# A change to a kernel

A Trainium2 kernel in raw Bass. Each change is traced through the code before it is run; then its result is given, and at the end why.

## The inputs

The reference program's inputs, by name, type and shape:

~~~text
x: float32 [8, 128, 128]
ctx_1024: float32 [8, 77, 128]
L0_attn_Q: float32 [64, 128, 16]
L0_attn_K: float32 [64, 128, 16]
L0_attn_V: float32 [64, 128, 16]
L0_attn_W: float32 [128, 64, 16]
L0_xattn_Wk: float32 [128, 128]
L0_xattn_Wv: float32 [128, 128]
L0_xattn_bv: float32 [128]
L0_xattn_Wq: float32 [128, 128]
L0_xattn_bq: float32 [128]
L0_xattn_Wo: float32 [128, 128]
L0_xattn_bo: float32 [128]
L0_ffn_gate_w: float32 [8, 128]
L0_ffn_wi_gate: float32 [8, 512, 128]
L0_ffn_wi_up: float32 [8, 512, 128]
L0_ffn_wo: float32 [8, 128, 512]
~~~

## The kernel

This version passes the check below. Parts that the changes do not touch are left out, as marked.

~~~python
from contextlib import ExitStack
import concourse.bass as bass
from concourse import mybir
F32 = mybir.dt.float32
F32R = mybir.dt.float32r
BF16 = mybir.dt.bfloat16
I32 = mybir.dt.int32
U32 = mybir.dt.uint32
ALU = mybir.AluOpType
ACT = mybir.ActivationFunctionType
AX_X = mybir.AxisListType.X
def decoder_layer(nc, x, ctxT, q_w, k_w, v_w, w_w, wkT, wvT, bv, wq, bq, woT, bo, gate_wT,
                  wgT, wuT, wdT, out):
    B, T, D = x.shape
    H = 2 * q_w.shape[1]
    DQ = q_w.shape[0] // 2
    DV = v_w.shape[1] // H
    S2 = ctxT.shape[1] // B
    E, F = wgT.shape[1:]
    N = B * T
    CAP = max(int(N / E * 1.25), 1)
    SLOTS = 2 * CAP
    P = 128
    assert T == P and D == P and 2 * DV == P and 2 * DQ == P
    GH = 4
    NG = H // GH
    G = B * NG
    NP = H // 2
    FC = F // P
    REST = SLOTS - 2 * P
    NT = 3
    TILES = [(0, P), (P, P), (2 * P, REST)]
    assert 0 < REST <= P
    ROW = D + 2
    EPS = 1e-5
    BIG = 1e30
    A_SCALE = -(DQ / D) / DQ
    Z_SCALE = (DV / D) ** 0.5 * (D / DV) ** 0.5 / H
    X_SCALE = -float(D) ** -0.5
    HALF = B * S2 // 2
    NV = 2
    VC = H * DV // NV
    TH = 2
    NJ = H // TH
    NTP = B // 2 * NJ
    TR = NJ + 2
    WR = 4
    LEAD = NG + 2
    disp = nc.dram_tensor("dispatched_rows", [E * SLOTS + 2 * B * P, ROW], F32).ap()
    acc = nc.dram_tensor("accumulated_out", [N + NT * P, D], F32).ap()
    with ExitStack() as ctx:
        def sb(name, shape, dt=F32):
            return ctx.enter_context(nc.sbuf_tensor(name, shape, dt))
        def sem(name):
            return ctx.enter_context(nc.semaphore(name))
        x2 = sb("x2", [P, B, D])
        bv_sb = sb("bv_sb", [P, 1])
        bq_sb = sb("bq_sb", [P, 1])
# ... lines 59 to 63 left out
        ident = sb("ident", [P, P])
        before = sb("before", [P, P], BF16)
# ... lines 66 to 79 left out
        rstd = sb("rstd", [P, 2])
# ... lines 81 to 99 left out
        with ExitStack() as attention_phase:
            def sb1(name, shape, dt=F32):
                return attention_phase.enter_context(nc.sbuf_tensor(name, shape, dt))
            with ExitStack() as weight_phase:
                def sb0(name, shape, dt=F32):
                    return weight_phase.enter_context(nc.sbuf_tensor(name, shape, dt))
# ... lines 106 to 153 left out
        eo = sb("eo", [P, 2, NT, D])
        ps = ctx.enter_context(nc.psum_tensor("ps", [P, 8, 512], F32))
        PROJ, SC, PT, YB, MB = [0, 1], [2, 3], 4, 5, [6, 7]
        GATE, UP, DT, OT, OUT_B = [0, 1], [2, 3], 4, 5, [6, 7]
        names = """qk_in vw_in ctx_in small_in gate_in consts_ok blank_ok blank_out
        mv1_ok rstd1_ok xn_ok xnT_ps xnT_hi_ok xnT_ok xnT_lo_ok A_ps A_hi_ok A_ok vw_hi_ok vw_lo_ok
        proj_ps proj_ok s_ps min_ok exp_ok sinv_ok pn_ok pt_ps pt_ok y_ps y_ok
        bq_ok wq_ok gw_ps gw_ok diff_ok pre_ps pre_ok vo_ps vo_ok za_ps z_ps x1_ok mv2_ok mv3_ok rstd2_ok rstd3_ok s2_ok x1T_ps
        x1T_ok s2_ps s2min_ok s2inv_ok p2_ok p2T_ps p2T_ok o2_ps x2_ok xn3_ok x2T_ps x2T_ok lg_ps
        top_ok ratio_ok wts_ok oh_ok pf_ps taken_ok slot_ok acc_out dve_step pool_step scattered
        w_hi_ok w_lo_ok dT_ps dT_hi_ok dT_ok g_ps u_ps sg_ok h_ok h_hi_ok h_lo_ok oT_ps oT_ok o_ps eo_ok
        added final""".split()
        S = {n: sem(n) for n in names}
        x_in = [sem(f"x_in{i}") for i in range(B // 2)]
        w_in = [sem(f"w_in{i}") for i in range(2)]
        rows_in = [sem(f"rows_in{e}") for e in range(E)]
        PLACE = dict(za=0, z=2, stat2=3, rstd2=4, tr2=4, x1T=5, sc2=6, min2=7, p2=8, trp2=9,
                     p2T=10, o2=12, stat3=12, rstd3=13, tr3=13, x2T=14, lg=16, choice=16, xn3=17,
                     ratio=18, pf=18, weights=19, slots=20, scatter=21)
        ORDER = dict(pe=["proj", "c0", "scores", "c1", "trp", "c2", "att", "c3"],
                     act=["proj", "c0", "c1", "exps", "c2", "y", "c3"],
                     dve=["c0", "c1", "min", "inv", "pt", "c2", "c3", "hi"],
                     pool=["c0", "norm", "c1", "lo", "c2", "c3"])
        STEPS = range(-2, G + 3 + max(PLACE.values()) // 4)
        def chain_at(n, place, steps):
            at = 4 * n + place
            found = []
            for b in range(B):
                for k in steps:
                    if 4 * (NG * b + NG + 2) + PLACE[k] == at:
                        found.append((b, k))
            return found
        def projections(n):
            uses = [("t", n + LEAD)] if n + LEAD < NTP else []
            b, k = divmod(n + 2, NG)
            if 0 <= b < B and k < NV:
                uses.append(("v", b, k))
            return uses
        USES = [("t", t) for t in range(LEAD - 2)] + [u for n in STEPS for u in projections(n)]
        TURN = {u: i for i, u in enumerate(USES)}
        PRE = {4 * n + p: 4 * (n + 2) + p for n in range(-2, 3) for p in range(4)}
        CHUNKS = 3 * WR
        FIRST_CHUNK = 3
        block = ctx.enter_context(nc.Block())
        @block.sync
        def _(sp):
            for i in range(B // 2):
                sp.dma_start(x_sb[:, 2 * i:2 * i + 2, :], x[2 * i:2 * i + 2].rearrange("b t d -> t b d")) \
                    .then_inc(x_in[i], 16)
                if i == 0:
                    sp.dma_start(kw_sb[:, :, :], k_w).then_inc(S["qk_in"], 16)
                    sp.dma_start(vw_sb[:, :], v_w).then_inc(S["vw_in"], 16)
            sp.dma_start(ww_sb[:, :, :], w_w).then_inc(S["gate_in"], 16)
            sp.dma_start(gw_sb[:, :], gate_wT).then_inc(S["gate_in"], 16)
            def load_expert(e):
                if e >= 2:
                    sp.wait_ge(S["w_hi_ok"], 3 * (e - 1))
                    sp.wait_ge(S["w_lo_ok"], 3 * (e - 1))
                sp.dma_start(w_raw[:, e % 2, 0, :], wgT[:, e, :]).then_inc(w_in[e % 2], 16)
                sp.dma_start(w_raw[:, e % 2, 1, :], wuT[:, e, :]).then_inc(w_in[e % 2], 16)
                sp.dma_start(w_raw[:, e % 2, 2, :], wdT[:, e, :, :].rearrange("p f d -> p (f d)")) \
                    .then_inc(w_in[e % 2], 16)
            load_expert(0)
            load_expert(1)
            sp.wait_ge(S["blank_ok"], 2)
            rows_of = disp[0:E * SLOTS, :].rearrange("(e s) r -> s e r", e=E)
            for i in range(2):
                sp.dma_start(rows_of[i:2 * P:2], blank[:, i, :].unsqueeze(1).to_broadcast([P, E, ROW])).then_inc(S["blank_out"], 16)
            sp.dma_start(rows_of[2 * P:SLOTS],
                         blank[0:REST, 2, :].unsqueeze(1).to_broadcast([REST, E, ROW])).then_inc(S["blank_out"], 16)
            sp.dma_start(acc[N:N + NT * P, :].rearrange("(t p) d -> p t d", p=P), blank[:, :, 0:D]) \
                .then_inc(S["blank_out"], 16)
            for b in range(B):
                if b + 2 < WR + 2:
                    load_expert(b + 2)
                sp.wait_ge(S["x2_ok"], b + 1)
                sp.dma_start(acc[b * T:(b + 1) * T, :], x2[:, b, :]).then_inc(S["acc_out"], 16)
            sp.wait_ge(S["scattered"], 2 * B * 16)
            for e in range(E):
                r = e * SLOTS
                sp.dma_start(dsp[:, e, 0:2, :], disp[r:r + 2 * P, :].rearrange("(p t) r -> p t r", t=2)) \
                    .then_inc(rows_in[e], 16)
                sp.dma_start(dsp[0:REST, e, 2, :], disp[r + 2 * P:r + SLOTS, :]).then_inc(rows_in[e], 16)
            for e in range(WR + 2, E):
                load_expert(e)
            sp.wait_ge(S["added"], 16 * NT * E)
            sp.dma_start(out.rearrange("b t d -> (b t) d"), acc[0:N, :]).then_inc(S["final"], 16)
            sp.wait_ge(S["final"], 16)
        @block.gpsimd
        def _(pool):
            g = nc.gpsimd
            n_link = [0]
            def link(ins):
                n_link[0] += 1
                ins.then_inc(S["pool_step"], 1)
                pool.wait_ge(S["pool_step"], n_link[0])
            g.memset(minus_half[:, :], -0.5)
# ... lines 251 to 253 left out
            link(g.memset(causal[:, :], 0.0))
            g.affine_select(out=causal[:, :], in_=causal[:, :], compare_op=ALU.is_ge, fill=BIG,
                            base=0, pattern=[[-1, P]], channel_multiplier=1).then_inc(S["consts_ok"], 1)
            for i in range(B // 2):
                pool.wait_ge(S["mv1_ok"], i + 1)
                two = rstd1[:, 2 * i:2 * i + 2]
                link(g.tensor_scalar(two, mv1[:, 2 * i:2 * i + 2, 1], EPS, None, ALU.add))
                g.tensor_tensor(two, two, minus_half[:, 0:2], ALU.pow).then_inc(S["rstd1_ok"], 1)
            g.tensor_scalar(centre[:, :], ident[:, :], -1.0 / D, None, ALU.add).then_inc(S["consts_ok"], 1)
            link(g.memset(before[:, :], 1.0))
            g.affine_select(out=before[:, :], in_=before[:, :], compare_op=ALU.is_ge, fill=0.0,
                            base=-1, pattern=[[1, P]], channel_multiplier=-1)
# ... lines 266 to 273 left out
            g.iota(rows[:, :, :, D + 1].bitcast(I32), pattern=[[T, B], [0, 2]], base=0,
                   channel_multiplier=1)
            g.memset(blank[:, :, 0:D + 1], 0.0).then_inc(S["blank_ok"], 1)
            g.iota(blank[:, :, D + 1].bitcast(I32), pattern=[[P, NT]], base=N,
                   channel_multiplier=1).then_inc(S["blank_ok"], 1)
            for i in range(NV):
                pool.wait_ge(S["vw_hi_ok"], i + 1)
                cols = slice(i * VC, (i + 1) * VC)
                g.tensor_tensor(vw_lo[:, cols], vw_sb[:, cols], vw_hi[:, cols].bitcast(F32), ALU.subtract) \
                    .then_inc(S["vw_lo_ok"], 1)
            def split_lo(i):
                e, k = divmod(i, 3)
                pool.wait_ge(S["w_hi_ok"], i + 1)
                g.tensor_tensor(w_lo[:, e % WR, k, :], w_raw[:, e % 2, k, :], w_hi[:, e % WR, k, :].bitcast(F32),
                                ALU.subtract).then_inc(S["w_lo_ok"], 1)
            def rstd_of(k, b):
                pool.wait_ge(S[f"mv{2 + k}_ok"], b + 1)
                if k and b:
                    pool.wait_ge(S["ratio_ok"], b)
                one = rstd[:, k:k + 1]
                link(g.tensor_scalar(one, mv[:, k, 1:2], EPS, None, ALU.add))
                g.tensor_tensor(one, one, minus_half[:, 0:1], ALU.pow).then_inc(S[f"rstd{2 + k}_ok"], 1)
            def chain(n, place):
                for b, k in chain_at(n, place, ("rstd2", "rstd3", "scatter")):
                    if k == "rstd2":
                        rstd_of(0, b)
                    elif k == "rstd3":
                        rstd_of(1, b)
                    else:
                        if b == 0:
                            pool.wait_ge(S["blank_out"], 16 * 4)
                        pool.wait_ge(S["slot_ok"], b + 1)
                        for c in range(2):
                            pool.indirect_dma_start(
                                out=disp, out_offset=bass.IndirectOffsetOnAxis(ap=slot[:, b, c:c + 1], axis=0),
                                in_=rows[:, b, c, :], in_offset=None).then_inc(S["scattered"], 16)
            for n in STEPS:
                for it in ORDER["pool"]:
# ... lines 312 to 336 left out
        @block.scalar
        def _(act):
            a = nc.scalar
            act.dma_start(qw_sb[:, :, :], q_w).then_inc(S["qk_in"], 16)
            act.dma_start(ctxT_sb[:, :], ctxT).then_inc(S["ctx_in"], 16)
            for dst, src in ((wkT_sb, wkT), (wvT_sb, wvT), (wq_sb, wq), (woT_sb, woT),
                             (bv_sb, bv.rearrange("(p a) -> p a", a=1)),
                             (bq_sb, bq.rearrange("(p a) -> p a", a=1)),
                             (bo_bc, bo.rearrange("(a d) -> a d", a=1).to_broadcast([S2, D]))):
                act.dma_start(dst[:, :], src).then_inc(S["small_in"], 16)
            for i in range(NG):
                act.wait_ge(S["A_ps"], i + 1)
                a.activation(A_hi[:, GH * i:GH * i + GH, :], ps[:, SC[i % 2], :], ACT.Copy,
                             scale=A_SCALE).then_inc(S["A_hi_ok"], 1)
            act.wait_ge(S["vw_in"], 16)
            for i in range(NV):
                a.copy(vw_hi[:, i * VC:(i + 1) * VC], vw_sb[:, i * VC:(i + 1) * VC]).then_inc(S["vw_hi_ok"], 1)
            for i in range(B // 2):
                act.wait_ge(S["xnT_ps"], i + 1)
                a.copy(xnT_hi[:, 2 * i:2 * i + 2, :], ps[:, MB[i % 2], 0:2 * T]).then_inc(S["xnT_hi_ok"], 1)
            def copy_projection(u):
                act.wait_ge(S["proj_ps"], TURN[u] + 1)
                src = ps[:, PROJ[TURN[u] % 2], :]
                if u[0] == "t":
                    if u[1] >= TR:
                        p, j = divmod(u[1] - TR, NJ)
                        act.wait_ge(S["s_ps"], NG * (2 * p + 1) + TH * j // GH + 1)
                    dst = tT_sb[:, u[1] % TR, :, :, :]
                else:
                    _, b, i = u
                    if b >= 2:
                        act.wait_ge(S["y_ps"], NG * (b - 1))
                    dst = v_sb[:, b % 2, i * (H // NV):(i + 1) * (H // NV), :]
                a.copy(dst, src).then_inc(S["proj_ok"], 1)
            def copy_y(i):
                b, k = divmod(i, 2)
                act.wait_ge(S["y_ps"], 2 * i + 2)
                if b >= 2:
                    act.wait_ge(S["z_ps"], b - 1)
                a.copy(yT_sb[:, b % 2, 4 * k:4 * k + 4, :], ps[:, YB, :]).then_inc(S["y_ok"], 1)
            def exps(n):
                act.wait_ge(S["min_ok"], n + 1)
                if n >= 3:
                    act.wait_ge(S["pn_ok"], n - 2)
                if n >= 4:
                    act.wait_ge(S["sinv_ok"], n - 3)
                for h in range(GH):
                    last = a.activation(p_sb[:, n % 3, h, :], s_sb[:, n % 2, h, :], ACT.Exp,
                                        bias=smin[:, n % 4, h:h + 1], scale=-1.0,
                                        accum_out=ssum[:, n % 4, h:h + 1])
                last.then_inc(S["exp_ok"], 1)
            def chain(n, place):
                for b, k in chain_at(n, place, ("x1T", "p2", "p2T", "x2T", "ratio")):
                    m = MB[b % 2]
                    if k == "x1T":
                        act.wait_ge(S["x1T_ps"], b + 1)
                        a.copy(x1T[:, :], ps[:, m, 0:T]).then_inc(S["x1T_ok"], 1)
                    elif k == "p2":
                        act.wait_ge(S["s2min_ok"], b + 1)
                        a.activation(p2[:, :], s2_sb[:, :], ACT.Exp, bias=s2min[:, :], scale=-1.0,
                                     accum_out=s2sum[:, :]).then_inc(S["p2_ok"], 1)
                    elif k == "p2T":
                        act.wait_ge(S["p2T_ps"], b + 1)
                        a.copy(p2T[:, :], ps[0:S2, m, 0:T]).then_inc(S["p2T_ok"], 1)
                    elif k == "x2T":
                        act.wait_ge(S["x2T_ps"], b + 1)
                        a.copy(x2T[:, :], ps[:, m, 0:T]).then_inc(S["x2T_ok"], 1)
                    else:
                        act.wait_ge(S["diff_ok"], b + 1)
                        act.wait_ge(S["rstd3_ok"], b + 1)
                        a.activation(ratio[:, :], diff[:, :], ACT.Exp, scale=rstd[:, 1:2]) \
                            .then_inc(S["ratio_ok"], 1)
            for t in range(LEAD - 2):
                copy_projection(("t", t))
            for n in STEPS:
                for it in ORDER["act"]:
                    if it == "proj":
# ... lines 414 to 421 left out
            def dispatch_hi(e):
                act.wait_ge(S["dT_ps"], e + 1)
                if e >= 2:
                    act.wait_ge(S["u_ps"], FC * (e - 1))
                a.copy(dT_hi[:, e % 2, :], ps[:, DT, 0:SLOTS]).then_inc(S["dT_hi_ok"], 1)
            def out_of(e):
                act.wait_ge(S["oT_ps"], e + 1)
                if e:
                    act.wait_ge(S["o_ps"], e)
                a.copy(oT[:, :], ps[:, OT, 0:SLOTS]).then_inc(S["oT_ok"], 1)
            def weigh(e):
                act.wait_ge(S["o_ps"], e + 1)
                if e >= 2:
                    act.wait_ge(S["added"], 16 * NT * (e - 1))
                for i, (t, m) in enumerate(TILES):
                    a.activation(eo[0:m, e % 2, i, :], ps[0:m, OUT_B[e % 2], i * D:(i + 1) * D], ACT.Copy,
                                         scale=dsp[0:m, e, i, D:D + 1]).then_inc(S["eo_ok"], 1)
            dispatch_hi(0)
            for e in range(E):
                for f in range(FC):
# ... lines 442 to 450 left out
                    if e >= 2:
                        act.wait_ge(S["oT_ps"], e - 1)
                    a.copy(hT_hi[:, e % 2, f, :], hT[:, i % 2, :]).then_inc(S["h_hi_ok"], 1)
                    if f == 2 and e:
                        out_of(e - 1)
# ... lines 456 to 460 left out
        def _(dve):
            v = nc.vector
            n_link = [0]
            def link(ins):
                n_link[0] += 1
                ins.then_inc(S["dve_step"], 1)
                dve.wait_ge(S["dve_step"], n_link[0])
            def layer_norm_1(i):
                dve.wait_ge(x_in[i], 16)
                for b in (2 * i, 2 * i + 1):
                    ins = v.bn_stats(stat1[:, b, :], x_sb[:, b, :])
                link(ins)
                for b in (2 * i, 2 * i + 1):
                    last = v.bn_aggr(mv1[:, b, :], stat1[:, b, :])
                last.then_inc(S["mv1_ok"], 1)
            def normed_1(i):
                dve.wait_ge(S["rstd1_ok"], i + 1)
                dve.wait_ge(S["mv1_ok"], i + 1)
                for b in (2 * i, 2 * i + 1):
                    last = v.tensor_scalar(xn[:, b, :], x_sb[:, b, :], mv1[:, b, 0:1], rstd1[:, b:b + 1],
                                           ALU.subtract, ALU.mult)
                last.then_inc(S["xn_ok"], 1)
            def transposed_1(i):
                dve.wait_ge(S["xnT_ps"], i + 1)
                dve.wait_ge(S["xnT_hi_ok"], i + 1)
                src = ps[:, MB[i % 2], 0:2 * T]
                two = xnT_hi[:, 2 * i:2 * i + 2, :].bitcast(F32).rearrange("p b t -> p (b t)")
                v.tensor_tensor(xnT_lo[:, 2 * i:2 * i + 2, :].rearrange("p b t -> p (b t)"), src, two,
                                ALU.subtract).then_inc(S["xnT_lo_ok"], 1)
                v.tensor_copy(xnT[:, 2 * i:2 * i + 2, :].rearrange("p b t -> p (b t)"), src) \
                    .then_inc(S["xnT_ok"], 1)
            def low_A(i):
                dve.wait_ge(S["A_hi_ok"], i + 1)
                v.scalar_tensor_tensor(out=A_lo[:, GH * i:GH * i + GH, :].rearrange("p h d -> p (h d)"),
                                       in0=ps[:, SC[i % 2], :], scalar=A_SCALE,
                                       in1=A_hi[:, GH * i:GH * i + GH, :].bitcast(F32)
                                       .rearrange("p h d -> p (h d)"),
                                       op0=ALU.mult, op1=ALU.subtract).then_inc(S["A_ok"], 1)
            layer_norm_1(0)
            normed_1(0)
            low_A(0)
            layer_norm_1(1)
            low_A(1)
            layer_norm_1(2)
            low_A(2)
            layer_norm_1(3)
            low_A(3)
            for i in range(1, B // 2):
                normed_1(i)
            for i in range(B // 2):
                transposed_1(i)
            def row_min(n):
                dve.wait_ge(S["s_ps"], n + 1)
                if n >= 2:
                    dve.wait_ge(S["exp_ok"], n - 1)
                for h in range(GH):
                    last = v.tensor_tensor_reduce(out=s_sb[:, n % 2, h, :], in0=ps[:, SC[n % 2], h * T:(h + 1) * T],
                                                  in1=causal[:, :], scale=1.0, scalar=3e38,
                                                  op0=ALU.add, op1=ALU.min, accum_out=smin[:, n % 4, h:h + 1])
                last.then_inc(S["min_ok"], 1)
            def inverse(n):
                dve.wait_ge(S["exp_ok"], n + 1)
                if n >= 4:
                    dve.wait_ge(S["pn_ok"], n - 3)
                v.reciprocal(sinv[:, n % 4, :], ssum[:, n % 4, :]).then_inc(S["sinv_ok"], 1)
            def copy_pt(n):
                dve.wait_ge(S["pt_ps"], n + 1)
                if n >= 2:
                    dve.wait_ge(S["y_ps"], n - 1)
                v.tensor_copy(pT_sb[:, n % 2, :, :], ps[:, PT, :]).then_inc(S["pt_ok"], 1)
            def pre_copy(i):
                dve.wait_ge(S["pre_ps"], i + 1)
# ... lines 533 to 541 left out
                else:
                    ins = v.tensor_copy(qbias[:, cols], src)
                ins.then_inc(S["pre_ok"], 1)
            def pre_vo(i):
                dve.wait_ge(S["vo_ps"], i + 1)
                v.tensor_tensor(vo[:, 4 * i:4 * i + 4, :], ps[0:S2, MB[i], :].rearrange("p (b d) -> p b d", b=4),
                                bo_bc[:, :].unsqueeze(1).to_broadcast([S2, 4, D]), ALU.add) \
                    .then_inc(S["vo_ok"], 1)
            def stats(k, src):
                link(v.bn_stats(stat[:, k, :], src))
                v.bn_aggr(mv[:, k, :], stat[:, k, :]).then_inc(S[f"mv{2 + k}_ok"], 1)
            def chain(n, place):
                for b, k in chain_at(n, place, ("stat2", "min2", "trp2", "stat3", "xn3", "choice",
                                                "weights", "slots")):
                    chain_step(b, k)
            def chain_step(b, k):
# ... lines 558 to 626 left out
            def split_hi(i):
                e, k = divmod(i, 3)
                dve.wait_ge(w_in[e % 2], 48 * (e // 2 + 1))
                if e >= WR:
                    dve.wait_ge(S["oT_ps"], e - WR + 1)
                v.tensor_copy(w_hi[:, e % WR, k, :], w_raw[:, e % 2, k, :]).then_inc(S["w_hi_ok"], 1)
# ... lines 633 to 661 left out
            def dispatch_lo(e):
                dve.wait_ge(S["dT_hi_ok"], e + 1)
                v.tensor_tensor(dT_lo[:, e % 2, :], ps[:, DT, 0:SLOTS], dT_hi[:, e % 2, :].bitcast(F32),
                                ALU.subtract).then_inc(S["dT_ok"], 1)
            def hidden_lo(i):
                e, f = divmod(i, FC)
                dve.wait_ge(S["h_hi_ok"], i + 1)
                v.tensor_tensor(hT_lo[:, e % 2, f, :], hT[:, i % 2, :], hT_hi[:, e % 2, f, :].bitcast(F32),
                                ALU.subtract).then_inc(S["h_lo_ok"], 1)
# ... lines 671 to 687 left out
        @block.tensor
        def _(pe):
            mm = nc.tensor.matmul
            pe.wait_ge(S["qk_in"], 32)
            for i in range(NG):
                if i >= 2:
                    pe.wait_ge(S["A_ok"], i - 1)
                for j in range(GH):
                    r, k = divmod(GH * i + j, H // 2)
                    last = mm(ps[:, SC[i % 2], j * D:(j + 1) * D], qw_sb[r * DQ:(r + 1) * DQ, k, :],
                              kw_sb[r * DQ:(r + 1) * DQ, k, :], start=True, stop=True)
                last.then_inc(S["A_ps"], 1)
            def transpose_x(i):
                pe.wait_ge(S["consts_ok"], 1)
                pe.wait_ge(S["xn_ok"], i + 1)
                if i >= 2:
                    pe.wait_ge(S["xnT_ok"], i - 1)
                for j in range(2):
                    last = nc.tensor.transpose(ps[:, MB[i % 2], j * T:(j + 1) * T], xn[:, 2 * i + j, :],
                                               ident[:, :])
                last.then_inc(S["xnT_ps"], 1)
            def split_mm(out_ap, w_hi_ap, w_lo_ap, m_hi_ap, m_lo_ap, start=True, stop=True):
                mm(out_ap, w_hi_ap, m_lo_ap, start=start, stop=False)
                mm(out_ap, w_hi_ap, m_hi_ap, start=False, stop=False)
                return mm(out_ap, w_lo_ap, m_hi_ap, start=False, stop=stop)
            def project(u):
                turn = TURN[u]
                if turn >= 2:
                    pe.wait_ge(S["proj_ok"], turn - 1)
                bank = ps[:, PROJ[turn % 2], :]
                if u[0] == "t":
                    p, j = divmod(u[1], NJ)
                    pe.wait_ge(S["xnT_lo_ok"], p + 1)
                    pe.wait_ge(S["A_ok"], TH * j // GH + 1)
                    for h in range(TH):
                        head = TH * j + h
                        last = split_mm(bank[:, h * 2 * T:(h + 1) * 2 * T], A_hi[:, head, :], A_lo[:, head, :],
                                        xnT_hi[:, 2 * p:2 * p + 2, :].rearrange("p b t -> p (b t)"),
                                        xnT_lo[:, 2 * p:2 * p + 2, :].rearrange("p b t -> p (b t)"))
                else:
                    _, b, i = u
                    pe.wait_ge(S["vw_lo_ok"], i + 1)
                    cols = slice(i * VC, (i + 1) * VC)
                    last = split_mm(bank, xnT_hi[:, b, :], xnT_lo[:, b, :], vw_hi[:, cols], vw_lo[:, cols])
                last.then_inc(S["proj_ps"], 1)
            def scores(n):
                b, g = divmod(n, NG)
                pe.wait_ge(S["proj_ok"], TURN["t", NJ * (b // 2) + GH * (g + 1) // TH - 1] + 1)
                pe.wait_ge(S["xnT_ok"], b // 2 + 1)
                if n >= 2:
                    pe.wait_ge(S["min_ok"], n - 1)
                else:
                    pe.wait_ge(S["A_ok"], NG)
                for j in range(GH):
                    t = NJ * (b // 2) + (GH * g + j) // TH
                    last = mm(ps[:, SC[n % 2], j * T:(j + 1) * T], tT_sb[:, t % TR, j % TH, b % 2, :],
                              xnT[:, b, :], start=True, stop=True)
                last.then_inc(S["s_ps"], 1)
            def transpose_p(n):
                pe.wait_ge(S["pn_ok"], n + 1)
                if n:
                    pe.wait_ge(S["pt_ok"], n)
                for j in range(GH):
                    last = nc.tensor.transpose(ps[:, PT, j * T:(j + 1) * T], pn_sb[:, n % 2, j, :],
                                               ident[:, :])
                last.then_inc(S["pt_ps"], 1)
            def attend(n):
                b, g = divmod(n, NG)
                pe.wait_ge(S["pt_ok"], n + 1)
                pe.wait_ge(S["proj_ok"], TURN["v", b, NV - 1] + 1)
                if n % 2 == 0 and n:
                    pe.wait_ge(S["y_ok"], n // 2)
                for j in range(GH):
                    col = ((n % 2) * 2 + j // 2) * T
                    r = (j % 2) * DV
                    last = mm(ps[r:r + DV, YB, col:col + T], v_sb[:, b % 2, GH * g + j, :],
                              pT_sb[:, n % 2, j, :], start=True, stop=True)
                last.then_inc(S["y_ps"], 1)
            def context(n, place):
                i = PRE.get(4 * n + place, -1)
                k, h = divmod(i, 2)
                if 0 <= i < 8:
                    if i == 0:
                        pe.wait_ge(S["ctx_in"], 16)
                        pe.wait_ge(S["small_in"], 16 * 7)
                        pe.wait_ge(S["xnT_ok"], B // 2)
                    if k == 2:
                        pe.wait_ge(S["pre_ok"], 2)
                        pe.wait_ge(S["wq_ok"], 1)
# ... lines 777 to 781 left out
                    mm(ps[:, MB[h], 0:HALF], w[:, :], src[:, h * HALF:(h + 1) * HALF],
                       start=True, stop=True).then_inc(S["pre_ps"], 1)
                elif 8 <= i < 10:
                    pe.wait_ge(S["pre_ok"], i - 1)
# ... lines 786 to 789 left out
                    last.then_inc(S["vo_ps"], 1)
                elif i == 10:
                    pe.wait_ge(S["vo_ok"], 1)
                    pe.wait_ge(S["consts_ok"], 2)
                    mm(ps[:, MB[0], 0:E], centre[:, :], gw_sb[:, :], start=True, stop=True) \
                        .then_inc(S["gw_ps"], 1)
            def chain(n, place):
                for b, k in chain_at(n, place, ("za", "z", "tr2", "sc2", "trp2", "o2", "tr3", "lg", "pf")):
                    chain_step(b, k)
            def chain_step(b, k):
                m = MB[b % 2]
                if k in ("za", "z"):
                    first = k == "za"
                    pe.wait_ge(S["y_ok"], 2 * b + (1 if first else 2))
                    if first:
                        pe.wait_ge(S["vo_ok"], 2)
                        pe.wait_ge(S["gw_ok"], 1)
                        if b >= 2:
                            pe.wait_ge(S["slot_ok"], b - 1)
                    for p in range(0 if first else NP // 2, NP // 2 if first else NP):
                        last = mm(ps[:, m, 0:D], yT_sb[:, b % 2, p, :], ww_sb[:, p, :],
                                  start=(p == 0), stop=(p == NP - 1))
                    last.then_inc(S["za_ps" if first else "z_ps"], 1)
                elif k == "tr2":
                    pe.wait_ge(S["x1_ok"], b + 1)
                    nc.tensor.transpose(ps[:, m, 0:T], x1[:, b % 2, :], ident[:, :]).then_inc(S["x1T_ps"], 1)
                elif k == "sc2":
                    pe.wait_ge(S["x1T_ok"], b + 1)
                    mm(ps[:, m, 0:S2], x1T[:, :], qk2[:, b * S2:(b + 1) * S2],
                       start=True, stop=True).then_inc(S["s2_ps"], 1)
                elif k == "trp2":
                    pe.wait_ge(S["p2_ok"], b + 1)
                    nc.tensor.transpose(ps[0:S2, m, 0:T], p2[:, :], ident[:, :]).then_inc(S["p2T_ps"], 1)
                elif k == "o2":
                    pe.wait_ge(S["p2T_ok"], b + 1)
                    mm(ps[:, m, 0:D], p2T[:, :], vo[:, b, :], start=True, stop=True).then_inc(S["o2_ps"], 1)
                elif k == "tr3":
                    pe.wait_ge(S["x2_ok"], b + 1)
                    nc.tensor.transpose(ps[:, m, 0:T], x2[:, b, :], ident[:, :]).then_inc(S["x2T_ps"], 1)
                elif k == "lg":
                    pe.wait_ge(S["x2T_ok"], b + 1)
                    mm(ps[:, m, 0:E], x2T[:, :], gw_centred[:, :], start=True, stop=True) \
                        .then_inc(S["lg_ps"], 1)
                elif k == "pf":
                    pe.wait_ge(S["oh_ok"], b + 1)
                    if b:
                        pe.wait_ge(S["taken_ok"], b)
                    mm(ps[:, m, 0:2 * E], before[:, :], oh[:, :, :].rearrange("p k e -> p (k e)"),
                       start=True, stop=False)
                    mm(ps[:, m, 0:2 * E], ones_b[:, :], taken[:, :, :].rearrange("p k e -> p (k e)"),
                       start=False, stop=True).then_inc(S["pf_ps"], 1)
            pe.wait_ge(S["gate_in"], 32)
            for i in range(B // 2):
                transpose_x(i)
            for t in range(LEAD - 2):
                project(("t", t))
            for n in STEPS:
                for it in ORDER["pe"]:
                    if it == "proj":
# ... lines 849 to 859 left out
            def dispatch(e):
                pe.wait_ge(rows_in[e], 32)
                if e:
                    pe.wait_ge(S["dT_ok"], e)
                for i, (t, m) in enumerate(TILES):
                    last = nc.tensor.transpose(ps[:, DT, t:t + m], dsp[0:m, e, i, 0:D], ident[0:m, 0:m])
                last.then_inc(S["dT_ps"], 1)
            def down(e):
                if e:
                    pe.wait_ge(S["oT_ok"], e)
                for f in range(FC):
                    pe.wait_ge(S["h_lo_ok"], FC * e + f + 1)
                    cols = slice(f * D, (f + 1) * D)
                    last = split_mm(ps[:, OT, 0:SLOTS], w_hi[:, e % WR, 2, cols], w_lo[:, e % WR, 2, cols],
                                    hT_hi[:, e % 2, f, :], hT_lo[:, e % 2, f, :],
                                    start=(f == 0), stop=(f == FC - 1))
                last.then_inc(S["oT_ps"], 1)
            def by_row(e):
                pe.wait_ge(S["oT_ok"], e + 1)
                if e >= 2:
                    pe.wait_ge(S["eo_ok"], NT * (e - 1))
                for i, (t, m) in enumerate(TILES):
                    last = nc.tensor.transpose(ps[0:m, OUT_B[e % 2], i * D:(i + 1) * D], oT[:, t:t + m],
                                               ident[:, :])
                last.then_inc(S["o_ps"], 1)
# ... lines 885 to 905 left out
def kernel(**inputs):
# ... lines 907 to 911 left out
    B, T, D = i["x"].shape
    DQ, _, H = i["L0_attn_Q"].shape
    DV = i["L0_attn_V"].shape[0]
    E, F, _ = i["L0_ffn_wi_gate"].shape
    def halves(w):
        return w.reshape(DQ, D, 2, H // 2).transpose(2, 0, 3, 1).reshape(2 * DQ, H // 2, D)
    arrays = {
        "x": i["x"],
        "ctxT": i["ctx_1024"].reshape(-1, D).T,
# ... lines 921 to 938 left out
    args = [nc.dram_tensor(k, v.shape, _mybir.dt.from_np(v.dtype), kind="ExternalInput").ap()
            for k, v in arrays.items()]
    out = nc.dram_tensor("out", (B, T, D), _mybir.dt.float32, kind="ExternalOutput").ap()
# ... lines 942 to 945 left out
~~~

## The check

Each version is built for the chip and then run in the instruction-level simulator with its race detector on. The run must end, and the outputs must be finite and agree with the reference within bounds. A version can fail by a data race, a semaphore race, a deadlock, NaN or inf, wrong values, a read of memory that it has not written, or a refusal by the build. The simulator fills memory that was never written with NaN and refuses most reads of bytes that still belong to an earlier tile.

## Change 1, to the kernel above

~~~diff
--- before.py
+++ after.py
@@ -154,9 +154,10 @@
         eo = sb("eo", [P, 2, NT, D])
         ps = ctx.enter_context(nc.psum_tensor("ps", [P, 8, 512], F32))
         PROJ, SC, PT, YB, MB = [0, 1], [2, 3], 4, 5, [6, 7]
+        A_BANK = [PT, YB] + MB
         GATE, UP, DT, OT, OUT_B = [0, 1], [2, 3], 4, 5, [6, 7]
-        names = """qk_in vw_in ctx_in small_in gate_in consts_ok blank_ok blank_out
-        mv1_ok rstd1_ok xn_ok xnT_ps xnT_hi_ok xnT_ok xnT_lo_ok A_ps A_hi_ok A_ok vw_hi_ok vw_lo_ok
+        names = """vw_in ctx_in small_in gate_in consts_ok blank_ok blank_out
+        mv1_ok rstd1_ok xn_ok xnT_ok xnT_lo_ok A_ps A_hi_ok A_ok vw_hi_ok vw_lo_ok
         proj_ps proj_ok s_ps min_ok exp_ok sinv_ok pn_ok pt_ps pt_ok y_ps y_ok
         bq_ok wq_ok gw_ps gw_ok diff_ok pre_ps pre_ok vo_ps vo_ok za_ps z_ps x1_ok mv2_ok mv3_ok rstd2_ok rstd3_ok s2_ok x1T_ps
         x1T_ok s2_ps s2min_ok s2inv_ok p2_ok p2T_ps p2T_ok o2_ps x2_ok xn3_ok x2T_ps x2T_ok lg_ps
@@ -164,6 +165,7 @@
         w_hi_ok w_lo_ok dT_ps dT_hi_ok dT_ok g_ps u_ps sg_ok h_ok h_hi_ok h_lo_ok oT_ps oT_ok o_ps eo_ok
         added final""".split()
         S = {n: sem(n) for n in names}
+        qk_in = [sem(f"qk_in{i}") for i in range(2)]
         x_in = [sem(f"x_in{i}") for i in range(B // 2)]
         w_in = [sem(f"w_in{i}") for i in range(2)]
         rows_in = [sem(f"rows_in{e}") for e in range(E)]
@@ -174,7 +176,10 @@
                      act=["proj", "c0", "c1", "exps", "c2", "y", "c3"],
                      dve=["c0", "c1", "min", "inv", "pt", "c2", "c3", "hi"],
                      pool=["c0", "norm", "c1", "lo", "c2", "c3"])
-        STEPS = range(-2, G + 3 + max(PLACE.values()) // 4)
+        V_LEAD = 1
+        PRE_FIRST = 4
+        PREP = dict(stats=-8, rstd=-7, norm=-5, low=3)
+        STEPS = range(-1, G + 3 + max(PLACE.values()) // 4)
         def chain_at(n, place, steps):
             at = 4 * n + place
             found = []
@@ -184,27 +189,50 @@
                         found.append((b, k))
             return found
         def projections(n):
-            uses = [("t", n + LEAD)] if n + LEAD < NTP else []
-            b, k = divmod(n + 2, NG)
+            uses = []
+            i, k = divmod(n + LEAD + 1, 2 * NG)
+            if 1 <= i < B // 2 and k == 0:
+                uses.append(("x", i))
+            if n < NJ - LEAD:
+                uses += [("t", t) for t in (2 * n + 4, 2 * n + 5)]
+            elif n + LEAD < NTP:
+                uses.append(("t", n + LEAD))
+            b, k = divmod(n + V_LEAD, NG)
             if 0 <= b < B and k < NV:
                 uses.append(("v", b, k))
             return uses
-        USES = [("t", t) for t in range(LEAD - 2)] + [u for n in STEPS for u in projections(n)]
+        def prepared(n, place, step):
+            i, at = divmod(4 * (n + LEAD + 1) + place, 8 * NG)
+            at -= 8 * NG if at > 4 * NG else 0
+            i += 1 if at < 0 else 0
+            return i if 1 <= i < B // 2 and at == PREP[step] else None
+        USES = [("x", 0), ("t", 0), ("t", 1)] + [u for n in STEPS for u in projections(n)]
         TURN = {u: i for i, u in enumerate(USES)}
-        PRE = {4 * n + p: 4 * (n + 2) + p for n in range(-2, 3) for p in range(4)}
+        PRE = {PRE_FIRST + i: i for i in range(11)}
         CHUNKS = 3 * WR
         FIRST_CHUNK = 3
         block = ctx.enter_context(nc.Block())
         @block.sync
         def _(sp):
-            for i in range(B // 2):
+            def load_x(i):
                 sp.dma_start(x_sb[:, 2 * i:2 * i + 2, :], x[2 * i:2 * i + 2].rearrange("b t d -> t b d")) \
                     .then_inc(x_in[i], 16)
-                if i == 0:
-                    sp.dma_start(kw_sb[:, :, :], k_w).then_inc(S["qk_in"], 16)
-                    sp.dma_start(vw_sb[:, :], v_w).then_inc(S["vw_in"], 16)
+            load_x(0)
+            for i in range(2):
+                half = slice(i * NP // 2, (i + 1) * NP // 2)
+                sp.dma_start(kw_sb[:, half, :], k_w[:, half, :]).then_inc(qk_in[i], 16)
+            sp.dma_start(vw_sb[:, :], v_w).then_inc(S["vw_in"], 16)
+            load_x(1)
+            sp.dma_start(ctxT_sb[:, :], ctxT).then_inc(S["ctx_in"], 16)
+            for dst, src in ((wkT_sb, wkT), (wvT_sb, wvT), (wq_sb, wq), (woT_sb, woT),
+                             (bv_sb, bv.rearrange("(p a) -> p a", a=1)),
+                             (bq_sb, bq.rearrange("(p a) -> p a", a=1)),
+                             (bo_bc, bo.rearrange("(a d) -> a d", a=1).to_broadcast([S2, D]))):
+                sp.dma_start(dst[:, :], src).then_inc(S["small_in"], 16)
             sp.dma_start(ww_sb[:, :, :], w_w).then_inc(S["gate_in"], 16)
             sp.dma_start(gw_sb[:, :], gate_wT).then_inc(S["gate_in"], 16)
+            load_x(2)
+            load_x(3)
             def load_expert(e):
                 if e >= 2:
                     sp.wait_ge(S["w_hi_ok"], 3 * (e - 1))
@@ -254,11 +282,12 @@
             link(g.memset(causal[:, :], 0.0))
             g.affine_select(out=causal[:, :], in_=causal[:, :], compare_op=ALU.is_ge, fill=BIG,
                             base=0, pattern=[[-1, P]], channel_multiplier=1).then_inc(S["consts_ok"], 1)
-            for i in range(B // 2):
+            def rstd_1(i):
                 pool.wait_ge(S["mv1_ok"], i + 1)
                 two = rstd1[:, 2 * i:2 * i + 2]
                 link(g.tensor_scalar(two, mv1[:, 2 * i:2 * i + 2, 1], EPS, None, ALU.add))
                 g.tensor_tensor(two, two, minus_half[:, 0:2], ALU.pow).then_inc(S["rstd1_ok"], 1)
+            rstd_1(0)
             g.tensor_scalar(centre[:, :], ident[:, :], -1.0 / D, None, ALU.add).then_inc(S["consts_ok"], 1)
             link(g.memset(before[:, :], 1.0))
             g.affine_select(out=before[:, :], in_=before[:, :], compare_op=ALU.is_ge, fill=0.0,
@@ -294,6 +323,9 @@
                 link(g.tensor_scalar(one, mv[:, k, 1:2], EPS, None, ALU.add))
                 g.tensor_tensor(one, one, minus_half[:, 0:1], ALU.pow).then_inc(S[f"rstd{2 + k}_ok"], 1)
             def chain(n, place):
+                i = prepared(n, place, "rstd")
+                if i is not None:
+                    rstd_1(i)
                 for b, k in chain_at(n, place, ("rstd2", "rstd3", "scatter")):
                     if k == "rstd2":
                         rstd_of(0, b)
@@ -337,26 +369,19 @@
         @block.scalar
         def _(act):
             a = nc.scalar
-            act.dma_start(qw_sb[:, :, :], q_w).then_inc(S["qk_in"], 16)
-            act.dma_start(ctxT_sb[:, :], ctxT).then_inc(S["ctx_in"], 16)
-            for dst, src in ((wkT_sb, wkT), (wvT_sb, wvT), (wq_sb, wq), (woT_sb, woT),
-                             (bv_sb, bv.rearrange("(p a) -> p a", a=1)),
-                             (bq_sb, bq.rearrange("(p a) -> p a", a=1)),
-                             (bo_bc, bo.rearrange("(a d) -> a d", a=1).to_broadcast([S2, D]))):
-                act.dma_start(dst[:, :], src).then_inc(S["small_in"], 16)
-            for i in range(NG):
+            for i in range(2):
+                half = slice(i * NP // 2, (i + 1) * NP // 2)
+                act.dma_start(qw_sb[:, half, :], q_w[:, half, :]).then_inc(qk_in[i], 16)
+            def high_A(i):
                 act.wait_ge(S["A_ps"], i + 1)
-                a.activation(A_hi[:, GH * i:GH * i + GH, :], ps[:, SC[i % 2], :], ACT.Copy,
+                a.activation(A_hi[:, GH * i:GH * i + GH, :], ps[:, A_BANK[i], :], ACT.Copy,
                              scale=A_SCALE).then_inc(S["A_hi_ok"], 1)
-            act.wait_ge(S["vw_in"], 16)
-            for i in range(NV):
-                a.copy(vw_hi[:, i * VC:(i + 1) * VC], vw_sb[:, i * VC:(i + 1) * VC]).then_inc(S["vw_hi_ok"], 1)
-            for i in range(B // 2):
-                act.wait_ge(S["xnT_ps"], i + 1)
-                a.copy(xnT_hi[:, 2 * i:2 * i + 2, :], ps[:, MB[i % 2], 0:2 * T]).then_inc(S["xnT_hi_ok"], 1)
             def copy_projection(u):
                 act.wait_ge(S["proj_ps"], TURN[u] + 1)
                 src = ps[:, PROJ[TURN[u] % 2], :]
+                if u[0] == "x":
+                    a.copy(xnT_hi[:, 2 * u[1]:2 * u[1] + 2, :], src[:, 0:2 * T]).then_inc(S["proj_ok"], 1)
+                    return
                 if u[0] == "t":
                     if u[1] >= TR:
                         p, j = divmod(u[1] - TR, NJ)
@@ -406,8 +431,16 @@
                         act.wait_ge(S["rstd3_ok"], b + 1)
                         a.activation(ratio[:, :], diff[:, :], ACT.Exp, scale=rstd[:, 1:2]) \
                             .then_inc(S["ratio_ok"], 1)
-            for t in range(LEAD - 2):
-                copy_projection(("t", t))
+            copy_projection(("x", 0))
+            high_A(0)
+            high_A(1)
+            copy_projection(("t", 0))
+            copy_projection(("t", 1))
+            high_A(2)
+            high_A(3)
+            act.wait_ge(S["vw_in"], 16)
+            for i in range(NV):
+                a.copy(vw_hi[:, i * VC:(i + 1) * VC], vw_sb[:, i * VC:(i + 1) * VC]).then_inc(S["vw_hi_ok"], 1)
             for n in STEPS:
                 for it in ORDER["act"]:
                     if it == "proj":
@@ -481,9 +514,8 @@
                                            ALU.subtract, ALU.mult)
                 last.then_inc(S["xn_ok"], 1)
             def transposed_1(i):
-                dve.wait_ge(S["xnT_ps"], i + 1)
-                dve.wait_ge(S["xnT_hi_ok"], i + 1)
-                src = ps[:, MB[i % 2], 0:2 * T]
+                dve.wait_ge(S["proj_ok"], TURN["x", i] + 1)
+                src = ps[:, PROJ[TURN["x", i] % 2], 0:2 * T]
                 two = xnT_hi[:, 2 * i:2 * i + 2, :].bitcast(F32).rearrange("p b t -> p (b t)")
                 v.tensor_tensor(xnT_lo[:, 2 * i:2 * i + 2, :].rearrange("p b t -> p (b t)"), src, two,
                                 ALU.subtract).then_inc(S["xnT_lo_ok"], 1)
@@ -492,23 +524,15 @@
             def low_A(i):
                 dve.wait_ge(S["A_hi_ok"], i + 1)
                 v.scalar_tensor_tensor(out=A_lo[:, GH * i:GH * i + GH, :].rearrange("p h d -> p (h d)"),
-                                       in0=ps[:, SC[i % 2], :], scalar=A_SCALE,
+                                       in0=ps[:, A_BANK[i], :], scalar=A_SCALE,
                                        in1=A_hi[:, GH * i:GH * i + GH, :].bitcast(F32)
                                        .rearrange("p h d -> p (h d)"),
                                        op0=ALU.mult, op1=ALU.subtract).then_inc(S["A_ok"], 1)
             layer_norm_1(0)
             normed_1(0)
-            low_A(0)
-            layer_norm_1(1)
-            low_A(1)
-            layer_norm_1(2)
-            low_A(2)
-            layer_norm_1(3)
-            low_A(3)
-            for i in range(1, B // 2):
-                normed_1(i)
-            for i in range(B // 2):
-                transposed_1(i)
+            transposed_1(0)
+            for i in range(NG):
+                low_A(i)
             def row_min(n):
                 dve.wait_ge(S["s_ps"], n + 1)
                 if n >= 2:
@@ -551,6 +575,10 @@
                 link(v.bn_stats(stat[:, k, :], src))
                 v.bn_aggr(mv[:, k, :], stat[:, k, :]).then_inc(S[f"mv{2 + k}_ok"], 1)
             def chain(n, place):
+                for k, step in (("stats", layer_norm_1), ("norm", normed_1), ("low", transposed_1)):
+                    i = prepared(n, place, k)
+                    if i is not None:
+                        step(i)
                 for b, k in chain_at(n, place, ("stat2", "min2", "trp2", "stat3", "xn3", "choice",
                                                 "weights", "slots")):
                     chain_step(b, k)
@@ -688,24 +716,13 @@
         @block.tensor
         def _(pe):
             mm = nc.tensor.matmul
-            pe.wait_ge(S["qk_in"], 32)
-            for i in range(NG):
-                if i >= 2:
-                    pe.wait_ge(S["A_ok"], i - 1)
+            def fold(i):
+                pe.wait_ge(qk_in[i // 2], 32)
                 for j in range(GH):
-                    r, k = divmod(GH * i + j, H // 2)
-                    last = mm(ps[:, SC[i % 2], j * D:(j + 1) * D], qw_sb[r * DQ:(r + 1) * DQ, k, :],
+                    k, r = divmod(GH * i + j, 2)
+                    last = mm(ps[:, A_BANK[i], j * D:(j + 1) * D], qw_sb[r * DQ:(r + 1) * DQ, k, :],
                               kw_sb[r * DQ:(r + 1) * DQ, k, :], start=True, stop=True)
                 last.then_inc(S["A_ps"], 1)
-            def transpose_x(i):
-                pe.wait_ge(S["consts_ok"], 1)
-                pe.wait_ge(S["xn_ok"], i + 1)
-                if i >= 2:
-                    pe.wait_ge(S["xnT_ok"], i - 1)
-                for j in range(2):
-                    last = nc.tensor.transpose(ps[:, MB[i % 2], j * T:(j + 1) * T], xn[:, 2 * i + j, :],
-                                               ident[:, :])
-                last.then_inc(S["xnT_ps"], 1)
             def split_mm(out_ap, w_hi_ap, w_lo_ap, m_hi_ap, m_lo_ap, start=True, stop=True):
                 mm(out_ap, w_hi_ap, m_lo_ap, start=start, stop=False)
                 mm(out_ap, w_hi_ap, m_hi_ap, start=False, stop=False)
@@ -714,7 +731,17 @@
                 turn = TURN[u]
                 if turn >= 2:
                     pe.wait_ge(S["proj_ok"], turn - 1)
+                    if USES[turn - 2][0] == "x":
+                        pe.wait_ge(S["xnT_ok"], USES[turn - 2][1] + 1)
                 bank = ps[:, PROJ[turn % 2], :]
+                if u[0] == "x":
+                    pe.wait_ge(S["consts_ok"], 1)
+                    pe.wait_ge(S["xn_ok"], u[1] + 1)
+                    for j in range(2):
+                        last = nc.tensor.transpose(bank[:, j * T:(j + 1) * T], xn[:, 2 * u[1] + j, :],
+                                                   ident[:, :])
+                    last.then_inc(S["proj_ps"], 1)
+                    return
                 if u[0] == "t":
                     p, j = divmod(u[1], NJ)
                     pe.wait_ge(S["xnT_lo_ok"], p + 1)
@@ -736,8 +763,6 @@
                 pe.wait_ge(S["xnT_ok"], b // 2 + 1)
                 if n >= 2:
                     pe.wait_ge(S["min_ok"], n - 1)
-                else:
-                    pe.wait_ge(S["A_ok"], NG)
                 for j in range(GH):
                     t = NJ * (b // 2) + (GH * g + j) // TH
                     last = mm(ps[:, SC[n % 2], j * T:(j + 1) * T], tT_sb[:, t % TR, j % TH, b % 2, :],
@@ -747,6 +772,8 @@
                 pe.wait_ge(S["pn_ok"], n + 1)
                 if n:
                     pe.wait_ge(S["pt_ok"], n)
+                else:
+                    pe.wait_ge(S["A_ok"], A_BANK.index(PT) + 1)
                 for j in range(GH):
                     last = nc.tensor.transpose(ps[:, PT, j * T:(j + 1) * T], pn_sb[:, n % 2, j, :],
                                                ident[:, :])
@@ -755,7 +782,9 @@
                 b, g = divmod(n, NG)
                 pe.wait_ge(S["pt_ok"], n + 1)
                 pe.wait_ge(S["proj_ok"], TURN["v", b, NV - 1] + 1)
-                if n % 2 == 0 and n:
+                if n == 0:
+                    pe.wait_ge(S["A_ok"], A_BANK.index(YB) + 1)
+                elif n % 2 == 0:
                     pe.wait_ge(S["y_ok"], n // 2)
                 for j in range(GH):
                     col = ((n % 2) * 2 + j // 2) * T
@@ -770,7 +799,7 @@
                     if i == 0:
                         pe.wait_ge(S["ctx_in"], 16)
                         pe.wait_ge(S["small_in"], 16 * 7)
-                        pe.wait_ge(S["xnT_ok"], B // 2)
+                        pe.wait_ge(S["A_ok"], NG)
                     if k == 2:
                         pe.wait_ge(S["pre_ok"], 2)
                         pe.wait_ge(S["wq_ok"], 1)
@@ -790,6 +819,7 @@
                     last.then_inc(S["vo_ps"], 1)
                 elif i == 10:
                     pe.wait_ge(S["vo_ok"], 1)
+                    pe.wait_ge(S["gate_in"], 32)
                     pe.wait_ge(S["consts_ok"], 2)
                     mm(ps[:, MB[0], 0:E], centre[:, :], gw_sb[:, :], start=True, stop=True) \
                         .then_inc(S["gw_ps"], 1)
@@ -838,11 +868,13 @@
                        start=True, stop=False)
                     mm(ps[:, m, 0:2 * E], ones_b[:, :], taken[:, :, :].rearrange("p k e -> p (k e)"),
                        start=False, stop=True).then_inc(S["pf_ps"], 1)
-            pe.wait_ge(S["gate_in"], 32)
-            for i in range(B // 2):
-                transpose_x(i)
-            for t in range(LEAD - 2):
-                project(("t", t))
+            project(("x", 0))
+            fold(0)
+            fold(1)
+            project(("t", 0))
+            project(("t", 1))
+            fold(2)
+            fold(3)
             for n in STEPS:
                 for it in ORDER["pe"]:
                     if it == "proj":
@@ -914,7 +946,7 @@
     DV = i["L0_attn_V"].shape[0]
     E, F, _ = i["L0_ffn_wi_gate"].shape
     def halves(w):
-        return w.reshape(DQ, D, 2, H // 2).transpose(2, 0, 3, 1).reshape(2 * DQ, H // 2, D)
+        return w.reshape(DQ, D, H // 2, 2).transpose(3, 0, 2, 1).reshape(2 * DQ, H // 2, D)
     arrays = {
         "x": i["x"],
         "ctxT": i["ctx_1024"].reshape(-1, D).T,
~~~

### Trace

1. Hunks in order.
 - Names: `A_BANK = [PT, YB] + MB` (banks 4, 5, 6, 7). `qk_in` is split in two; `xnT_ps` and `xnT_hi_ok` are dropped.
 - Schedule: `V_LEAD`, `PRE_FIRST`, `PREP`; STEPS starts at -1; `projections` gains "x" uses and two t per step for small n; `prepared` is new; USES and PRE change.
 - sync: half loads of kw_sb, the ctx and small loads, load_x reordered.
 - gpsimd: rstd_1(0) up front, the rest from chain.
 - scalar: half loads of qw_sb, high_A, and xnT_hi copied from PROJ.
 - vector: transposed_1 reads PROJ, low_A reads A_BANK, the later layer_norm_1, normed_1 and transposed_1 come from chain.
 - tensor: fold, "x" in project, moved waits, gate_in wait moved to context.
 - host: `halves` interleaves heads.

2. Constants. Four A_BANK entries for NG folds and load_x(0..3) give NG = 4, H = 16, NP = 8, B = 8. Then LEAD = 6, NJ = 8, NTP = 32, TR = 10, G = 32.

3. Loads. Is any wait met by the wrong DMA? qk_in[i] gets one kw half and one qw half, 16 each, and `pe.wait_ge(qk_in[i // 2], 32)` needs both in full. The Trainium skill's DMA page says only the full count means the data landed; 32 is the full count for two. ctx_in 16, small_in 16*7 and gate_in 32 are totals as well. Closed.

4. Head order. fold uses `k, r = divmod(GH * i + j, 2)`; halves gives row r*DQ+dq, column k, for head 2k+r. Folds 0 and 1 use k = 0..3, which is half 0. The values agree.

5. fold and banks. Fold i now alternates r = 0, 1 inside one bank: stationary rows 0-63, then 64-127, into different columns of bank A_BANK[i]. In the old code one fold kept one r. Can two row tiles write one bank at once? The Trainium skill's PSUM page says different row tiles may not access the same bank at the same time and that software must order them. No wait stands between these matmuls, so this is a real chip hazard. Whether the check's detector models concurrency between two TensorE instructions is not shown by printed lines. It stays a possible fault.

6. A_BANK reuse. transpose_p(0) waits A_ok 1 for bank 4, attend(0) waits A_ok 2 for bank 5, context 0 waits A_ok 4 for banks 6 and 7. low_A increments in order after reading. scores no longer shares SC with A. These close.

7. USES by hand. Turns: x0=0, t0=1, t1=2. n=-1: t2=3, t3=4, v00=5. n=0: t4=6, t5=7, v01=8. n=1: divmod(1+7, 8) = (1, 0), so x1=9; 1 < 2, so t6=10 and t7=11; divmod(2, 4) = (0, 2), no v. n=2: t8=12. n=9: x2, t15; n=10: t16. n=25 gives t31. Every t appears once.

8. x0 at start. PE puts x0 in bank 0; t1 is turn 2 and waits proj_ok 1 and xnT_ok 1. DVE runs `transposed_1(0)` before the low_A loop, and ACT copies x0 first. t0 needs xnT_lo_ok 1 and A_ok 1, from high_A(0) and low_A(0). No cycle here.

9. Preparation of x1. stats: 32-8 = 24 = 4*6+0, so n=-1 place 0; rstd 25, n=-1 place 1; norm 27, n=-1 place 3. All precede x1 at n=1, and within n=-1 DVE and Pool wait in turn. low: 35 = 4*8+3, so n=1, place 3.

10. Who frees x1's bank? At n=1 PE's order begins with "proj": project(x1), project(t6), project(t7). t7 is turn 11, and `if USES[turn - 2][0] == "x"` finds USES[9] = x1, so PE waits `S["xnT_ok"]` for 2. Only transposed_1(1) gives that, in DVE's c3 of step 1. DVE's order is c0, c1, min, inv, pt, c2, c3, hi. Does DVE reach c3 without PE work that lies after proj of step 1?

11. row_min(m) waits s_ps m+1, given by scores(m). PE's scores at step 1 come after proj. If both loops handle index n at step n, row_min(1) waits for s_ps 2, while PE stands at t7 before issuing scores(1). PE then waits for DVE and DVE for PE. The loop bodies (PE 849-859, the DVE loop) are left out. Other lines bound them: za and z run at step 4b+6 and z at c2 needs attend(4b+3) issued before c2, so attend lags at most two steps. The scores, min, exps, norm, trp, att pipeline fits in that with scores and min at n. A min lagging one step would avoid this wait, and nothing printed excludes it.

12. A second route. context(0) is at 4n+place = 4, that is n=1 c0 on PE, also after proj. pre_copy(0) waits pre_ps 1. `pe.wait_ge(S["pre_ok"], 2)` at i=4 (n=2, c0) suggests pre_copy follows context closely, so DVE may need pre_ps within step 1 before c3. Its call site is also left out. That would form the same cycle independently.

13. Do x2 and x3 suffer? At n=9, x2 and t15 are the only uses; the turn+2 use is t16 at n=10, after DVE's c3 of step 9. No cycle. Only n=1, with two t after x, puts the bank's next user in the same step. t8, which needs xnT_lo_ok 2, is at n=2 and would be safe.

14. Other moves. xnT_ok follows both reads of PROJ, so bank reuse is ordered; copy_projection of t7 waits proj_ps 12, which never comes if PE is stuck. The gate_in wait precedes gw_sb's use at i=10, at n=3; za comes later at step 6, so ww_sb is covered.

15. Weighing. The row-tile hazard of step 5 comes earlier in time but its detection is unsure. The wait of t7 on DVE's c3 in step 1, against row_min(1) needing scores(1), would stop every schedule if min runs at index n, as the pipeline suggests. The forecast is a hang, with a bank conflict second.

Verdict before the run: it deadlocks (chance of passing: 17 in 100).

### Result

The version failed with a data race.

~~~text
PsumBankConflict: PSUM bank conflict (core 0): PE WRITE(ps) and the earlier PE WRITE(ps) both use PSUM bank 4, partitions 0-31, and nothing orders them: the earlier instruction is PE instruction #3 and engine PE is only synchronized with PE instructions through #0. PSUM collision: two Tensor Engine matmuls from different row tiles (stationary operands at SBUF partitions 0 and 64, tiling mode 64x128) write the same PSUM bank quadrant (partitions 0-127 and 0-127) without ordering. The PE array runs different row tiles of one tiling mode concurrently; on trn2 this is NRT error 1004 (PSUM_COLLISION) at 4 or more fp32 columns per matmul and silently wrong sums at 1-2 columns.
Prior Instruction I-2478 :  PE Matmult wait:S[qk_in0]>=32 out=[dt.float32@ps_set+2048:[[4096, 128], [1, 128]]] in=[dt.float32@kw_sb_set:[[1024, 64], [1, 128]], dt.float32@qw_sb_set:[[1024, 64], [1, 128]]] start_tensor_calc=True stop_tensor_calc=True tile_size=(64, 128) tile_position=(0, 0) 
Current Instruction I-2479 :  PE Matmult out=[dt.float32@ps_set+2176:[[4096, 128], [1, 128]]] in=[dt.float32@kw_sb_set+65536:[[1024, 64], [1, 128]], dt.float32@qw_sb_set+65536:[[1024, 64], [1, 128]]] start_tensor_calc=True stop_tensor_calc=True tile_size=(64, 128) tile_position=(64, 0) 
~~~

## Trying a fix

Step 5 found it: instructions I-2478 and I-2479 are fold(0)'s first two matmuls, at SBUF partitions 0 and 64, both writing bank 4. `k, r = divmod(GH * i + j, 2)` mixes them. Each bank needs one r; `halves` must keep each fold pair inside one loaded half.

~~~diff
--- before.py
+++ after.py
@@ -720,5 +720,5 @@
                 pe.wait_ge(qk_in[i // 2], 32)
                 for j in range(GH):
-                    k, r = divmod(GH * i + j, 2)
+                    k, r = GH * (i // 2) + j, i % 2
                     last = mm(ps[:, A_BANK[i], j * D:(j + 1) * D], qw_sb[r * DQ:(r + 1) * DQ, k, :],
                               kw_sb[r * DQ:(r + 1) * DQ, k, :], start=True, stop=True)
@@ -947,5 +947,5 @@
     E, F, _ = i["L0_ffn_wi_gate"].shape
     def halves(w):
-        return w.reshape(DQ, D, H // 2, 2).transpose(3, 0, 2, 1).reshape(2 * DQ, H // 2, D)
+        return w.reshape(DQ, D, H // 8, 2, 4).transpose(3, 0, 2, 4, 1).reshape(2 * DQ, H // 2, D)
     arrays = {
         "x": i["x"],
~~~

Folds 0 and 2 now use row 0, folds 1 and 3 row 64, each in its own bank of `A_BANK`. Folds 0 and 1 read k 0 to 3, folds 2 and 3 read k 4 to 7, so the `qk_in` halves still match, and the host puts head 8*(i//2)+4*(i%2)+j there. The wait of t7 on `xnT_ok` 2 in step 1 is untouched; a deadlock hidden by the first fault is the more likely outcome. Chance of passing: 32 in 100.

The patched version deadlocked.

~~~text
DeadlockException: Deadlock detected!
simulate(): machine quiescent with 18 timeline(s) still parked — deadlock:
  Core 0: DVE waits for PE, PE waits for DVE.
  Core 0: DVE is stuck at I-1369 (TensorScalarPtr, kernel.py:561): pre_ps (Sem133) is 0 and must be >= 1. PE I-2600 (Matmult, kernel.py:811) would add 1, but comes 8 instructions after I-2590, where PE is stuck; 7 more instructions would add to it.
  Core 0: PE is stuck at I-2590 (EventSemaphore, just before kernel.py:727): xnT_ok (Sem110) is 1 and must be >= 2. DVE I-1386 (TensorCopy, kernel.py:5
~~~

### A second try, on top of the first

The first fault is gone and a hidden one shows. PE at I-2590 waits for `xnT_ok` 2 and DVE at I-1369 for `pre_ps` 1; the message is cut after that. `projections(1)` gives x1 turn 9, t6 turn 10, t7 turn 11, so t7 takes x1's bank and the added `if USES[turn - 2][0] == "x"` wait stops PE. `transposed_1(1)` frees the bank only at place 3 of step 1. DVE stands earlier, likely in `pre_copy(0)`, and PE's `context(0)` follows its projections. A repair must put the bank's next user in a later step. Appending x after the t uses gives t6, t7, x1 turns 9, 10, 11; turn 13, t9, comes at step 3. An x1 in an earlier step would need `PREP` moved too.

~~~diff
--- before.py
+++ after.py
@@ -191,11 +191,11 @@
         def projections(n):
             uses = []
-            i, k = divmod(n + LEAD + 1, 2 * NG)
-            if 1 <= i < B // 2 and k == 0:
-                uses.append(("x", i))
             if n < NJ - LEAD:
                 uses += [("t", t) for t in (2 * n + 4, 2 * n + 5)]
             elif n + LEAD < NTP:
                 uses.append(("t", n + LEAD))
+            i, k = divmod(n + LEAD + 1, 2 * NG)
+            if 1 <= i < B // 2 and k == 0:
+                uses.append(("x", i))
             b, k = divmod(n + V_LEAD, NG)
             if 0 <= b < B and k < NV:
~~~

In step 1 PE now waits only for copies that ACT makes, then reaches `context(0)` and `scores(2)`. t8, turn 12, needs `xnT_lo_ok` 2 at step 2, after DVE's place 3 of step 1. For x2 and x3 the turn two later falls in step 11 or 19. `TURN` follows the new order everywhere. What remains is the left-out allocation and loops, where a buffer shared with the later normalisation could race. A pass is likelier than not. Chance of passing: 77 in 100.

The patched version passed the check.

The pass confirms both repairs together; the run of the first try showed only that the bank conflict was gone, and the patched version was not run on a chip. Both faults are cured. Given up are mixed row tiles within a fold and x1's place ahead of t6 and t7. "PE now waits only for copies that ACT makes" is false: x1 also waits for DVE's `xn_ok` 2, and t6 for DVE's `A_ok` 4. "Each bank needs one r" is too strict: a bank may take both with a wait between them, as before the change. So is "A repair must put the bank's next user in a later step": it is enough that DVE reaches `transposed_1(1)` before it waits for work that PE issues after t7. Where DVE stood rested on a left-out call site.

## Why change 1 failed

By the Trainium skill's PSUM page, TensorE writes from different row tiles need an order between them before they may use one bank. In the kernel before the change, folds 0 and 1 kept r=0 and folds 2 and 3 r=1, and `pe.wait_ge(S["A_ok"], i - 1)` stood before a bank changed rows.

The second fault has its own rule: an engine must not wait for a step that another engine reaches only after work which the first has still to issue. Before the change, the transposes and their waits for `xnT_ok` ended before the loop over `STEPS`.

The bank conflict is real on a chip too: the page reports error 1004 at 4 or more fp32 columns per matmul, and these matmuls have 128.

The trace in hindsight. Step 5 reached the first fault, with the missing wait, then set it aside: "Whether the check's detector models concurrency between two TensorE instructions is not shown". Yet the check lists a data race among its failures, and the overlap is an error on the chip. The pair is unordered on every schedule and comes before the loop over `STEPS`, so it had to rank first.

The hang that step 15 ranked higher was real but hidden. The first try's run bears out steps 7 to 10, and the route of step 12: DVE was short of `pre_ps` 1. The route of step 11, through a `row_min` in step 1 of the loop, stays unsettled, since DVE stopped before reaching it. Step 13 holds: the x uses at n=9 and n=17 did not need the move. In the patched version x1 is turn 11, and the bank's next user comes at step 3.

To carry over. When a change regroups matmuls whose operands start at different partitions, list the row tile of each write per PSUM bank and 32-partition quadrant. Two row tiles of one tiling mode in one quadrant of a bank with no wait or explicit drain between them is a conflict even on one engine, and it outranks a hang that comes later and is argued only with an if. That hang still has to be followed up: it may be the next fault.
